# A change to a kernel

A Trainium2 kernel in raw Bass. Each change is traced through the code before it is run; then its result is given, and at the end why.

## The inputs

From the reference program:

~~~python
kernel_name = 'mk_adaln_d1_jaxref_r8_4c14a4'
~~~

The reference program's inputs, by name, type and shape:

~~~text
L0_attn_x: float32 [8, 256, 128]
L0_attn_w_down_q: float32 [64, 128]
L0_attn_w_down_kv: float32 [64, 128]
L0_attn_w_up_q: float32 [1024, 64]
L0_attn_w_up_k: float32 [1024, 64]
L0_attn_w_up_v: float32 [1024, 64]
L0_attn_w_out: float32 [128, 1024]
L0_attn_ln_scale: float32 [128]
L0_attn_ln_bias: float32 [128]
L0_ffn_gate_w: float32 [64, 128]
L0_ffn_gate_bias: float32 [64]
L0_ffn_eg_w: float32 [64, 64, 128]
L0_ffn_eu_w: float32 [64, 64, 128]
L0_ffn_ed_w: float32 [64, 128, 64]
L0_ffn_sg_w: float32 [128, 128]
L0_ffn_su_w: float32 [128, 128]
L0_ffn_sd_w: float32 [128, 128]
L0_c: float32 [8, 128]
L0_wmod: float32 [128, 768]
~~~

## The kernel

This version passes the check below. Parts that the changes do not touch are left out, as marked.

~~~python
from contextlib import ExitStack
from itertools import count
import numpy as np
import concourse.bass as bass
from concourse import mybir
F32 = mybir.dt.float32
F32R = mybir.dt.float32r
ALU = mybir.AluOpType
ACT = mybir.ActivationFunctionType
AX = mybir.AxisListType
ds = bass.ds
P = 128
B, SEQ, D = 8, 256, 128
T = B * SEQ
NT = T // P
CH = 512
NCH = T // CH
H, DH, DL = 16, 64, 64
NP = H // 2
E, INTER, K_EXP = 64, 64, 6
G, K_GRP = 8, 4
NPAIR = 1 + E // 2
WCOL = 512
WVAL = 384
LN_EPS = 1e-5
QK_SCALE = DH ** -0.5
TAKEN = -3e38
FILLER = -2e38
SWAP = [i ^ 1 for i in range(32)]
def bcast(ap, axis, n):
    return ap.unsqueeze(axis).to_broadcast([*ap.shape[:axis], n, *ap.shape[axis:]])
def wait(eng, sem, value):
    if isinstance(value, int) and value <= 0:
        return
    eng.wait_ge(sem, value)
def chunks(eng):
    yield 0
    with eng.Fori(1, NCH - 1) as c:
        yield c
    yield NCH - 1
def batches(eng):
    yield 0
    yield 1
    with eng.Fori(2, B - 1) as b:
        yield b
    yield B - 1
def steps(eng):
    for b in batches(eng):
        for j in range(NP):
            yield b * NP + j, b, j
def later(b, j, by):
    if j + by < 0:
        return None if isinstance(b, int) and b == 0 else (b - 1, j + by + NP)
    if j + by >= NP:
        return None if isinstance(b, int) and b == B - 1 else (b + 1, j + by - NP)
    return b, j + by
def behind(b, by):
    return not isinstance(b, int) or b >= by
def pairs(eng):
    yield 0, 0, 1
    yield 1, 1, 2
    with eng.Fori(1, (NPAIR - 1) // 2) as i:
        yield 2 * i, 0, i + 1
        yield 2 * i + 1, 1, i + 2
    yield NPAIR - 1, 0, None
def adaln_kernel(nc, io, out):
    ctx = ExitStack()
    with ctx:
        attn_mem, ahead_mem, moe_mem = ExitStack(), ExitStack(), ExitStack()
        def sb(name, shape, dt=F32, where=ctx):
            return where.enter_context(nc.sbuf_tensor(name, shape, dt))
        def sem(name):
            return ctx.enter_context(nc.semaphore(name))
        x_sb = sb("x_sb", [P, NT, D])
        mod = sb("mod", [P, B, 6, D])
# ... lines 76 to 78 left out
        w_raw = [sb(f"w_raw{i}", [P, WCOL]) for i in range(2)]
        w_hi = [sb(f"w_hi{i}", [P, WCOL], F32R) for i in range(2)]
# ... lines 81 to 106 left out
        with attn_mem:
            def asb(name, shape, dt=F32, where=attn_mem):
                return sb(name, shape, dt, where)
            cq = asb("cq", [P, T], F32R)
            ckv = asb("ckv", [P, T], F32R)
            ckv_tok = asb("ckv_tok", [P, NT, DL])
            w_up_hi = asb("w_up_hi", [P, 2, H * DH], F32R)
            w_up_lo = asb("w_up_lo", [P, 2, H * DH], F32R)
            w_vo = asb("w_vo", [P, NP, D])
            h0 = asb("h0", [P, NT, D])
            hT = asb("hT", [P, CH])
            hn = asb("hn", [P, 4, D])
            rope = asb("rope", [P, 2, SEQ])
            w_down = asb("w_down", [P, 2, 2 * DL])
            ln_col = asb("ln_col", [P, 2])
            with ahead_mem:
                w_up = asb("w_up", [P, 2, H * DH], where=ahead_mem)
                wv_diag = asb("wv_diag", [P, NP, P], where=ahead_mem)
                wo_t = asb("wo_t", [P, NP, D], where=ahead_mem)
                c_t = asb("c_t", [P, B], where=ahead_mem)
                c_rep = asb("c_rep", [P, B, P], where=ahead_mem)
                w_mod = asb("w_mod", [P, 6 * D], where=ahead_mem)
                gate_sign = asb("gate_sign", [P, B, D], where=ahead_mem)
                gate_size = asb("gate_size", [P, B, D], where=ahead_mem)
            scaled = [asb(f"scaled{i}", [P, CH]) for i in range(2)]
            swapped = [asb(f"swapped{i}", [P, CH]) for i in range(2)]
            qk = [asb(f"qk{i}", [P, CH]) for i in range(4)]
            row_max = [asb(f"row_max{i}", [P, 4]) for i in range(2)]
            neg_max = [asb(f"neg_max{i}", [P, 4]) for i in range(2)]
            row_sum = [asb(f"row_sum{i}", [P, 4]) for i in range(2)]
            inv_sum = [asb(f"inv_sum{i}", [P, 4]) for i in range(2)]
            probs = [asb(f"probs{i}", [P, 4, SEQ]) for i in range(2)]
            probs_t = [asb(f"probs_t{i}", [P, 2, CH]) for i in range(2)]
# ... lines 140 to 143 left out
            def msb(name, shape, dt=F32):
                return sb(name, shape, dt, moe_mem)
            silu_g = [msb(f"silu_g{i}", [P, CH]) for i in range(4)]
            h_u = [msb(f"h_u{i}", [P, CH]) for i in range(4)]
            h_e = [msb(f"h_e{i}", [P, CH]) for i in range(4)]
            h_hi = [msb(f"h_hi{i}", [P, CH], F32R) for i in range(4)]
            h_lo = [msb(f"h_lo{i}", [P, CH], F32R) for i in range(4)]
            y_t = [msb(f"y_t{i}", [P, CH]) for i in range(2)]
            y = [msb(f"y{i}", [P, 4, D]) for i in range(2)]
        ps = ctx.enter_context(nc.psum_tensor("ps", [P, 8, CH], F32))
        hT_ps, tok_ps = ps[:, 2, :], ps[:, 5, :]
        lat_ps = [ps[:, 3 + i, :] for i in range(2)]
        up_ps = [ps[:, i, :] for i in range(2)]
        s_ps = ps[:, 2:4, :].rearrange("p h (c k) -> p (h c) k", c=2)
        t_ps = [ps[:, 4 + i, :] for i in range(2)]
        o_ps = ps[:, 6, :]
        f_ps = ps[:, 7, 0:2 * D]
        side_ps = ps[:, 6, SEQ:2 * SEQ]
        acc = [ps[:, 4 + i, :] for i in range(4)]
        def ring(u, c, r):
            return ps[:, (3 * c + r) % 4, :]
        in_names = ("x", "c_t", "w_mod", "w_down", "w_up", "wv_diag", "wo_t", "ln_col", "rope",
                    "ident", "gate_w", "gate_b")
        in_x = [sem(f"in_x{c}") for c in range(NCH)]
        in_s = {n: sem("in_" + n) for n in in_names[1:]}
        in_w = [sem("in_w_even"), sem("in_w_odd")]
        (c_silu, c_spread, mod_mm, mod_copied, mod_one, w_up_split_hi, w_up_split,
         wvo_mm, wvo_ready) = map(sem, (
            "c_silu", "c_spread", "mod_mm", "mod_copied", "mod_one", "w_up_split_hi", "w_up_split",
            "wvo_mm", "wvo_ready"))
# ... lines 174 to 184 left out
        half_ready, sign_ready, size_ready, gate_ready = map(sem, (
            "half_ready", "sign_ready", "size_ready", "gate_ready"))
# ... lines 187 to 204 left out
        def _(sp):
            sp.dma_start(c_t[:, :], io["c_t"]).then_inc(in_s["c_t"], 16)
            sp.dma_start(w_mod[:, :], io["w_mod"]).then_inc(in_s["w_mod"], 16)
            xv = io["x"].rearrange("(c t p) d -> c p t d", c=NCH, p=P)
            for c in range(NCH):
                sp.dma_start(x_sb[:, 4 * c:4 * c + 4, :], xv[c]).then_inc(in_x[c], 16)
            for name, tile in (("ident", ident), ("ln_col", ln_col), ("w_down", w_down), ("w_up", w_up),
                               ("rope", rope), ("wv_diag", wv_diag), ("wo_t", wo_t),
                               ("gate_w", gate_w)):
                t = tile[(slice(None),) * len(tile.shape)]
                sp.dma_start(t, io[name]).then_inc(in_s[name], 16)
            sp.dma_start(gate_b[:, :], io["gate_b"].to_broadcast([P, E])).then_inc(in_s["gate_b"], 16)
            for p, par, _ in pairs(sp):
                wait(sp, w_split, p - 1)
                sp.dma_start(w_raw[par][:, :], io["w_pairs"][ds(p, 1)].rearrange("o p n -> (o p) n")
                             ).then_inc(in_w[par], 16)
            ov = out.rearrange("(c t p) d -> c p t d", c=NCH, p=P)
            for c in range(NCH):
# ... lines 223 to 226 left out
        def _(pe):
            pe.wait_ge(c_spread, 1)
            pe.wait_ge(in_s["w_mod"], 16)
            for b in range(B):
                mm = pe.matmul(ps[:, b // 2, (b % 2) * 2 * D:(b % 2 + 1) * 2 * D], c_rep[:, b, :],
                               w_mod[:, 0:2 * D], start=True, stop=True)
                if b % 2:
                    mm.then_inc(mod_mm, 1)
            def other_rows(batches):
                for b in batches:
                    if b >= 4:
                        pe.wait_ge(mod_copied, b + 1)
                    pe.matmul(ps[:, 4 + b % 4, :], c_rep[:, b, :], w_mod[:, 2 * D:6 * D], start=True,
                              stop=True).then_inc(mod_mm, 1)
            other_rows(range(4))
            pe.wait_ge(in_s["ident"], 16)
            pe.wait_ge(in_s["w_down"], 16)
            pe.wait_ge(mod_copied, B // 2)
            def project(n, b, j):
                wait(pe, swap_ready, n - 1)
                for half, lat in ((0, cq), (1, ckv)):
                    for w in (w_up_hi, w_up_lo):
                        mm = pe.matmul(up_ps[j % 2][:, half * SEQ:(half + 1) * SEQ],
                                       w[:, half, j * P:(j + 1) * P], lat[:, ds(b * SEQ, SEQ)],
                                       start=(w is w_up_hi), stop=(w is w_up_lo))
                mm.then_inc(up_mm, 1)
            for c in chunks(pe):
                if isinstance(c, int) and c == NCH - 1:
                    pe.wait_ge(cq_ready, 1)
                    pe.wait_ge(ckv_ready, 1)
                    pe.wait_ge(w_up_split, 4)
                    for n in range(3):
                        project(n, 0, n)
                pe.wait_ge(hn_ready, 4 * c + 4)
                for k in range(4):
                    mm = pe.transpose(hT_ps[:, k * P:(k + 1) * P], hn[:, k, :], ident[:, :])
                mm.then_inc(hT_mm, 1)
                if isinstance(c, int) and c == 0:
                    other_rows(range(4, B))
                pe.wait_ge(hT_ready, c + 1)
                if isinstance(c, int) and c == 0:
                    pe.wait_ge(mod_copied, B // 2 + 6)
                wait(pe, cq_ready, c)
                wait(pe, ckv_ready, c)
                wait(pe, ckvt_ready, c)
                pe.matmul(lat_ps[0], w_down[:, 0, :], hT[:, :], start=True, stop=True)
                pe.matmul(lat_ps[1], w_down[:, 1, :], hT[:, :], start=True, stop=True)
                for k in range(4):
                    mm = pe.matmul(tok_ps[:, k * DL:(k + 1) * DL], hT[:, k * P:(k + 1) * P],
                                   w_down[:, 1, 0:DL], start=True, stop=True)
                mm.then_inc(lat_mm, 1)
                if isinstance(c, int) and c == 0:
                    pe.wait_ge(in_s["wv_diag"], 16)
                    pe.wait_ge(in_s["wo_t"], 16)
                    pe.wait_ge(mod_copied, B // 2 + B)
                    for j in range(NP):
                        mm = pe.matmul(ps[:, 6 + j // 4, (j % 4) * D:(j % 4 + 1) * D],
                                       wv_diag[:, j, :], wo_t[:, j, :], start=True, stop=True)
                    mm.then_inc(wvo_mm, 1)
            pe.wait_ge(cq_ready, NCH)
            pe.wait_ge(ckv_ready, NCH)
            pe.wait_ge(ckvt_ready, NCH)
            pe.wait_ge(wvo_ready, 1)
            def score(n, b, j):
                pe.wait_ge(qk_ready, n + 1)
                for h in range(2):
                    wait(pe, exp_done, 4 * n - 2 + 2 * h)
                    r = slice(DH * h, DH * (h + 1))
                    for qh in range(2):
                        mm = pe.matmul(s_ps[:, 2 * h + qh, :], qk[j % 4][r, qh * P:(qh + 1) * P],
                                       qk[j % 4][r, SEQ:2 * SEQ], start=True, stop=True)
                    mm.then_inc(s_mm, 1)
            def turn(n, b, j):
                for h in range(2):
                    pe.wait_ge((probs0_ready, probs1_ready)[h], 2 * n + 2 if h == 0 else n + 1)
                    wait(pe, (t0_copied, t1_copied)[h], n)
                    for kh in range(2):
                        for qh in range(2):
                            at = kh * SEQ + qh * P
                            mm = pe.transpose(t_ps[h][:, at:at + P],
                                              probs[j % 2][:, 2 * h + qh, kh * P:(kh + 1) * P], ident[:, :])
                    mm.then_inc(t_mm, 1)
            def mix(n, b, j):
                pe.wait_ge(t0_copied, n + 1)
                pe.wait_ge(t1_copied, n + 1)
                pe.wait_ge(kv_ready, b + 1)
                wait(pe, mix_ready, n)
                for kh in range(2):
                    for h in range(2):
                        mm = pe.matmul(o_ps[DL * h:DL * (h + 1), 0:SEQ], kv_now[:, kh, :],
                                       probs_t[j % 2][:, h, kh * SEQ:(kh + 1) * SEQ],
                                       start=(kh == 0), stop=(kh == 1))
                mm.then_inc(pv_mm, 1)
            def finish(n, b, j):
                pe.wait_ge(mix_ready, n + 1)
                if j == 0:
                    wait(pe, fin_copied, b)
                for qh in range(2):
                    mm = pe.matmul(f_ps[:, qh * D:(qh + 1) * D], mix_t[j % 2][:, qh * P:(qh + 1) * P],
                                   w_vo[:, j, :], start=(j == 0 and qh == 0), stop=(j == NP - 1),
                                   skip_group_check=True)
                mm.then_inc(fin_mm, 1)
            def h2_turn(b):
                pe.wait_ge(h2_ready, b + 1)
                for k in range(2):
                    mm = pe.transpose(side_ps[:, k * P:(k + 1) * P], h2_now[:, k, :], ident[:, :])
                mm.then_inc(h2t_mm, 1)
            def route(b):
                pe.wait_ge(h2t_ready, b + 1)
                for k in range(2):
                    mm = pe.matmul(side_ps[:, k * E:(k + 1) * E], h2t_now[:, k * P:(k + 1) * P],
                                   gate_w[:, :], start=True, stop=True)
                mm.then_inc(logit_mm, 1)
            def comb_turn(b, to):
                pe.wait_ge(comb2_ready, b + 1)
                for k in range(2):
                    mm = pe.transpose(to[:, k * P:(k + 1) * P], comb_2[:, k, :], ident[:, :])
                mm.then_inc(combt_mm, 1)
            score(0, 0, 0)
            pe.wait_ge(in_s["gate_w"], 16)
            for n, b, j in steps(pe):
                side = None
# ... lines 349 to 369 left out
            route(B - 2)
            def product(bank, w, par, cols, c, first=True, last=True):
                for a, x, k in ((w_hi, h2_hi, 0), (w_hi, h2_lo, 1), (w_lo, h2_hi, 2)):
                    mm = pe.matmul(bank, a[par][:, cols], x[:, c * CH:(c + 1) * CH],
                                   start=(k == 0), stop=(k == 2))
                return mm
            def down(u, c, par, first, last):
                pe.wait_ge(hlo_ready, u + 1)
                wcols = slice(256, 384)
                for a, x, k in ((w_hi, h_hi, 0), (w_hi, h_lo, 1), (w_lo, h_hi, 2)):
                    mm = pe.matmul(acc[c], a[par][:, wcols], x[c][:, :], start=(first and k == 0),
                                   stop=(last and k == 2), skip_group_check=True)
                mm.then_inc(down_mm, 1)
            pe.wait_ge(ones_ready, 2)
            for p, par, _ in pairs(pe):
                shared = isinstance(p, int) and p == 0
                pe.wait_ge(w_split, p + 1)
                for c in range(NCH):
                    u = p * NCH + c
                    wait(pe, he_ready, u - 1)
                    if shared:
                        pe.wait_ge(h2lo_ready, 2 * c + 2)
                    product(ring(u, c, 0), None, par, slice(0, 128), c).then_inc(gate_mm, 1)
                    if shared and c == 2:
                        pe.wait_ge(exp_ready, B - 1)
# ... lines 395 to 397 left out
                    wait(pe, silu_ready, u)
                    product(ring(u, c, 1), None, par, slice(128, 256), c).then_inc(upx_mm, 1)
                    wait(pe, hu_ready, u)
                    if isinstance(p, int) and p == 1:
                        pe.wait_ge(combs_ready, 2 * c + 2)
                    right = ones[:, :] if shared else comb_s[:, c * CH:(c + 1) * CH]
                    pe.matmul(ring(u, c, 2), w_hi[par][:, 384:512], right, start=True,
                              stop=True).then_inc(sel_mm, 1)
                    if shared and c < 2:
                        continue
# ... lines 408 to 415 left out
                    if shared and c == 2:
                        pe.wait_ge(t1_copied, B * NP)
                    down(u - 2, (c - 2) % 4, par if c >= 2 else 1 - par,
                         isinstance(p, int) and u - 2 < NCH, False)
            U = NPAIR * NCH
# ... lines 421 to 429 left out
        def _(dve):
            word = count()
            def wait_by_memset(sem, value):
                dve.wait_ge(sem, value)
                at = next(word) % P
                dve.memset(unused[:, at:at + 1], 0.0)
            def layernorm_stats(src, k0, st, ag, rs, done, tiles=4):
                for k in range(tiles):
                    dve.bn_stats(stats[:, k0 + k, :], src(k)).then_inc(st, 1)
                wait_by_memset(st, tiles * done + tiles)
                for k in range(tiles):
                    dve.bn_aggr(mv[:, k0 + k, :], stats[:, k0 + k, :]).then_inc(ag, 1)
                dve.wait_ge(ag, tiles * done + tiles)
                dve.tensor_scalar(var_eps[:, k0:k0 + tiles], mv[:, k0:k0 + tiles, 1], LN_EPS, None,
                                  ALU.add).then_inc(rs[0], 1)
            def normalise(dst, src, k0, rs, done, ready, tiles=4):
                dve.wait_ge(rs[1], done + 1)
                for k in range(tiles):
                    dve.tensor_scalar(dst(k), src(k), mv[:, k0 + k, 0:1], rstd[:, k0 + k:k0 + k + 1],
                                      ALU.subtract, ALU.mult).then_inc(ready, 1)
            dve.wait_ge(c_silu, 1)
            dve.tensor_copy(c_rep[:, :, :], c_t[:, :].unsqueeze(2).to_broadcast([P, B, P])
                            ).then_inc(c_spread, 1)
            def one_more(batches, row, copied):
                dve.wait_ge(mod_copied, copied)
                dve.tensor_scalar(mod[:, batches, row, :], mod[:, batches, row, :], 1.0, None, ALU.add
                                  ).then_inc(mod_one, 1)
            def latent_low(c):
                for bank, lat, hi, ready in ((0, cq, cq_hi, cq_ready), (1, ckv, ckv_hi, ckv_ready)):
                    dve.wait_ge(hi, c + 1)
                    dve.tensor_tensor(lat[DL:P, ds(c * CH, CH)], lat_ps[bank][DL:P, :],
                                      lat[DL:P, ds(c * CH, CH)], ALU.subtract).then_inc(ready, 1)
            def x_tile(c, k):
                return x_sb[:, ds(c * 4 + k, 1), :]
            def h0_tile(c, k):
                return h0[:, ds(c * 4 + k, 1), :]
            def stats_a(c):
                layernorm_stats(lambda k: x_tile(c, k), 0, st_a, ag_a, rs_a, c)
            def rotate(n, b, j):
                dve.wait_ge(up_mm, n + 1)
                wait(dve, qk_ready, n - 1)
                dve.tensor_tensor(scaled[j % 2][:, :].rearrange("p (a t) -> p a t", a=2),
                                  up_ps[j % 2].rearrange("p (a t) -> p a t", a=2),
                                  bcast(rope[:, 0, :], 1, 2), ALU.mult).then_inc(scaled_ready, 1)
                dve.stream_shuffle(swapped[j % 2][:, :], up_ps[j % 2], SWAP).then_inc(swap_ready, 1)
            dve.wait_ge(in_x[0], 16)
            stats_a(0)
            for c in chunks(dve):
                if isinstance(c, int) and c == NCH - 1:
                    dve.wait_ge(in_s["rope"], 16)
                    for n in range(3):
                        rotate(n, 0, n)
                normalise(lambda k: h0_tile(c, k), lambda k: x_tile(c, k), 0, rs_a, c, nm_a)
                if isinstance(c, int) and c == 0:
                    one_more(slice(0, 2), 1, 1)
                    dve.wait_ge(mod_one, 1)
                dve.wait_ge(nm_a, 4 * c + 4)
                h0c = h0[:, ds(c * 4, 4), :].rearrange("p (b t) d -> p b t d", t=2)
                dve.tensor_tensor(h0c, h0c, bcast(mod[:, ds(c * 2, 2), 1, :], 2, 2), ALU.mult
                                  ).then_inc(ml_a, 1)
                dve.wait_ge(ml_a, c + 1)
                dve.tensor_tensor(h0c, h0c, bcast(mod[:, ds(c * 2, 2), 0, :], 2, 2), ALU.add
                                  ).then_inc(h0_ready, 1)
                wait_by_memset(h0_ready, c + 1)
                layernorm_stats(lambda k: h0_tile(c, k), 4, st_b, ag_b, rs_b, c)
                if isinstance(c, int) and c == 0:
                    for k in range(1, NCH):
                        dve.wait_ge(in_x[k], 16)
                if not (isinstance(c, int) and c > 0):
                    stats_a(c + 1)
                wait(dve, hT_mm, c)
                normalise(lambda k: hn[:, k:k + 1, :], lambda k: h0_tile(c, k), 4, rs_b, c, hn_ready)
                if isinstance(c, int) and c == 0:
                    one_more(slice(2, B), 1, B // 2)
                    dve.wait_ge(mod_one, 2)
                else:
                    latent_low(c - 1)
            one_more(slice(0, B), 4, B // 2 + B)
            for i, a in enumerate((2, 5)):
                gate = mod[:, :, a, :]
                dve.tensor_scalar(gate_sign[:, :, :], gate, 0.0, 0.5, ALU.is_ge, ALU.subtract
                                  ).then_inc(sign_ready, 1)
                dve.wait_ge(sign_ready, i + 1)
                dve.scalar_tensor_tensor(gate_size[:, :, :], gate, 4.0, gate_sign[:, :, :], ALU.mult,
                                         ALU.mult).then_inc(size_ready, 1)
                dve.wait_ge(size_ready, i + 1)
                dve.scalar_tensor_tensor(gate, gate_size[:, :, :], 0.5, gate_sign[:, :, :], ALU.max,
                                         ALU.mult).then_inc(gate_ready, 1)
                dve.wait_ge(gate_ready, i + 1)
            dve.wait_ge(in_w[0], 16)
            dve.tensor_copy(w_hi[0][:, :], w_raw[0][:, :]).then_inc(w_rounded, 1)
            latent_low(NCH - 1)
            def maximum(n, b, j):
                for h in range(2):
                    rows = slice(2 * h, 2 * h + 2)
                    dve.wait_ge(s_mm, 2 * n + h + 1)
                    dve.tensor_reduce(row_max[j % 2][:, rows], s_ps[:, rows, :], AX.X, ALU.max
                                      ).then_inc(max_ready, 1)
                    dve.wait_ge(max_ready, 2 * n + h + 1)
                    dve.tensor_scalar(neg_max[j % 2][:, rows], row_max[j % 2][:, rows], -QK_SCALE, None,
                                      ALU.mult).then_inc(neg_ready, 1)
            def invert(n, b, j):
                dve.wait_ge(exp_done, 4 * n + 4)
                dve.reciprocal(inv_sum[j % 2][:, :], row_sum[j % 2][:, :]).then_inc(inv_ready, 1)
                dve.wait_ge(inv_ready, n + 1)
                for i in range(2):
                    dve.tensor_scalar(probs[j % 2][:, i, :], probs[j % 2][:, i, :],
                                      inv_sum[j % 2][:, i:i + 1], None, ALU.mult).then_inc(probs0_ready, 1)
            def output(b):
                dve.wait_ge(fin_mm, NP * b + NP)
                dve.wait_ge(x2_ready, b + 1)
                dve.tensor_tensor(att_y[:, :, :], f_ps.rearrange("p (t d) -> p t d", t=2),
                                  h0[:, ds(b * 2, 2), :], ALU.add).then_inc(fin_copied, 1)
            def h2_stats(b):
                wait_by_memset(x2_ready, b + 2)
                layernorm_stats(lambda k: x_sb[:, ds(2 * b + k, 1), :], 8, st_c, ag_c, rs_c, b, 2)
            def h2_scale(b):
                wait(dve, h2t_mm, b)
                normalise(lambda k: h2_now[:, k:k + 1, :], lambda k: x_sb[:, ds(2 * b + k, 1), :],
                          8, rs_c, b, nm_c, 2)
            def h2_shift(b):
                dve.wait_ge(nm_c, 2 * b + 2)
                dve.tensor_tensor(h2_now[:, :, :], h2_now[:, :, :],
                                  mod[:, ds(b, 1), 4, :].to_broadcast([P, 2, D]), ALU.mult
                                  ).then_inc(ml_c, 1)
                dve.wait_ge(ml_c, b + 1)
                dve.tensor_tensor(h2_now[:, :, :], h2_now[:, :, :],
                                  mod[:, ds(b, 1), 3, :].to_broadcast([P, 2, D]), ALU.add
                                  ).then_inc(h2_ready, 1)
            sc = scores[:, :, 0:E]
            by_group = sc.rearrange("p t (g e) -> p t g e", g=G)
            def group_scores(b):
                dve.wait_ge(exp_ready, b + 1)
                dve.tensor_scalar(sc, sc, 1.0, None, ALU.add).then_inc(plus_ready, 1)
                dve.wait_ge(plus_ready, b + 1)
                dve.reciprocal(sc, sc).then_inc(sig_ready, 1)
                dve.wait_ge(sig_ready, b + 1)
                dve.tensor_tensor(sc, sc, bcast(gate_b[:, :], 1, 2), ALU.add).then_inc(sc_ready, 1)
                dve.wait_ge(sc_ready, b + 1)
                dve.tensor_reduce(grp[:, :, 0:G], by_group, AX.X, ALU.max).then_inc(gm_ready, 1)
            def take(picked, top, of, n, keep, found, cleared, taken, b):
                for k in range(2):
                    dve.max(top[:, k, :], of[:, k, 0:n]).then_inc(found, 1)
                dve.wait_ge(found, 2 * b + 2)
                dve.memset(top[:, :, keep:8], FILLER).then_inc(cleared, 1)
                wait_by_memset(cleared, b + 1)
                for k in range(2):
                    dve.match_replace(picked[:, k, :], top[:, k, :], of[:, k, :], TAKEN
                                      ).then_inc(taken, 1)
            def choose_groups(b):
                wait_by_memset(gm_ready, b + 1)
                take(grp_chosen, grp_top, grp, G, K_GRP, gtop, gtop_set, gpick, b)
            def mask_groups(b):
                dve.wait_ge(gpick, 2 * b + 2)
                dve.tensor_scalar(grp_mask[:, :, :], grp_chosen[:, :, 0:G], TAKEN, None, ALU.is_equal
                                  ).then_inc(gmask_ready, 1)
                dve.wait_ge(gmask_ready, b + 1)
                dve.tensor_tensor(by_group, by_group,
                                  grp_mask[:, :, :].unsqueeze(3).to_broadcast([P, 2, G, E // G]),
                                  ALU.mult).then_inc(masked_ready, 1)
            def choose_experts(b):
                wait_by_memset(masked_ready, b + 1)
                take(chosen, exp_top, scores, E, K_EXP, etop, etop_set, epick, b)
            def weights_sum(b):
                dve.wait_ge(epick, 2 * b + 2)
                dve.scalar_tensor_tensor(comb[:, :, :], chosen[:, :, 0:E], TAKEN, sc, ALU.is_equal,
                                         ALU.mult).then_inc(comb_ready, 1)
                dve.wait_ge(comb_ready, b + 1)
                dve.tensor_reduce(comb_sum[:, :], comb[:, :, :], AX.X, ALU.add).then_inc(csum_ready, 1)
                dve.wait_ge(csum_ready, b + 1)
                dve.tensor_scalar(comb_sum[:, :], comb_sum[:, :], 1e-8, None, ALU.add).then_inc(ceps, 1)
                dve.wait_ge(ceps, b + 1)
                dve.reciprocal(comb_inv[:, :], comb_sum[:, :]).then_inc(cinv, 1)
            def expert_weights(b):
                dve.wait_ge(cinv, b + 1)
                wait(dve, combt_mm, b)
                for half in range(2):
                    ins = dve.tensor_tensor(comb_2[:, :, half * E:(half + 1) * E], comb[:, :, :],
                                            comb_inv[:, :].unsqueeze(2).to_broadcast([P, 2, E]),
                                            ALU.mult)
                ins.then_inc(comb2_ready, 1)
            def comb_low(b):
                dve.wait_ge(comb_hi, b + 1)
                cs = comb_s[E:P, ds(b * SEQ, SEQ)]
                dve.tensor_tensor(cs, combt_now[E:P, :], cs, ALU.subtract).then_inc(combs_ready, 1)
            maximum(0, 0, 0)
            invert(0, 0, 0)
            dve.wait_ge(in_s["gate_b"], 16)
            dve.wait_ge(filler_ready, 3)
            for n, b, j in steps(dve):
                if later(b, j, 1):
                    maximum(n + 1, *later(b, j, 1))
                for stage, when, by in ((group_scores, 0, 2), (choose_groups, 1, 2),
                                        (mask_groups, 2, 2), (choose_experts, 3, 2),
                                        (weights_sum, 4, 2), (expert_weights, 5, 2),
                                        (h2_shift, 6, 1), (comb_low, 7, 2)):
                    if j == when and behind(b, by):
                        stage(b - by)
                for stage, by in ((rotate, 3), (invert, 1)):
                    if later(b, j, by):
                        stage(n + by, *later(b, j, by))
                for stage, when, by in ((output, 1, 1), (h2_stats, 3, 1), (h2_scale, 5, 1)):
# ... lines 632 to 637 left out
            def round_weights(par, value):
                dve.wait_ge(in_w[par], value)
                dve.tensor_copy(w_hi[par][:, :], w_raw[par][:, :]).then_inc(w_rounded, 1)
            for p, par, loads in pairs(dve):
                for c in range(NCH):
# ... lines 643 to 667 left out
            for c in range(NCH):
                dve.wait_ge(y_mm, c + 1)
                wait(dve, stored, 16 * (c - 1))
                dve.tensor_tensor(y[c % 2][:, :, :].rearrange("p (b t) d -> p b t d", t=2),
                                  ps[:, c, :].rearrange("p (b t d) -> p b t d", t=2, d=D),
                                  bcast(mod[:, 2 * c:2 * c + 2, 5, :], 2, 2), ALU.mult
                                  ).then_inc(y_gated, 1)
                dve.wait_ge(y_gated, c + 1)
# ... lines 676 to 678 left out
        def _(act):
            act.wait_ge(in_s["c_t"], 16)
            act.activation(c_t[:, :], c_t[:, :], ACT.Silu).then_inc(c_silu, 1)
            for k in range(B // 2):
                act.wait_ge(mod_mm, k + 1)
                act.copy(mod[:, 2 * k:2 * k + 2, 0:2, :].rearrange("p b a d -> p b (a d)"),
                         ps[:, k, :].rearrange("p (b d) -> p b d", b=2)).then_inc(mod_copied, 1)
            def other_rows(batches):
                for b in batches:
                    act.wait_ge(mod_mm, B // 2 + b + 1)
                    act.copy(mod[:, b, 2:6, :].rearrange("p a d -> p (a d)"), ps[:, 4 + b % 4, :]
                             ).then_inc(mod_copied, 1)
            act.wait_ge(in_s["w_up"], 16)
            act.copy(w_up_hi[:, :, :], w_up[:, :, :]).then_inc(w_up_split_hi, 1)
            other_rows(range(4))
            act.wait_ge(in_s["ln_col"], 16)
            for c in chunks(act):
                act.wait_ge(hT_mm, c + 1)
                wait(act, lat_mm, c)
                act.activation(hT[:, :], hT_ps, ACT.Identity, bias=ln_col[:, 1:2],
                               scale=ln_col[:, 0:1]).then_inc(hT_ready, 1)
                if isinstance(c, int) and c == 0:
                    other_rows(range(4, B))
                act.wait_ge(lat_mm, c + 1)
                act.copy(cq[:, ds(c * CH, CH)], lat_ps[0]).then_inc(cq_hi, 1)
                act.copy(ckv[:, ds(c * CH, CH)], lat_ps[1]).then_inc(ckv_hi, 1)
                act.copy(ckv_tok[:, ds(c * 4, 4), :], tok_ps[:, 0:4 * DL].rearrange(
                    "p (t d) -> p t d", t=4)).then_inc(ckvt_ready, 1)
                if isinstance(c, int) and c == 0:
                    act.wait_ge(wvo_mm, 1)
                    act.copy(w_vo[:, :, :], ps[:, 6:8, :].rearrange("p a (b d) -> p (a b) d", d=D)
                             ).then_inc(wvo_ready, 1)
            def exponent(n, b, j):
                wait(act, t_mm, 2 * (n - 1))
                wait(act, inv_ready, n - 1)
                for i in range(4):
                    if i % 2 == 0:
                        act.wait_ge(neg_ready, 2 * n + i // 2 + 1)
                    act.activation(probs[j % 2][:, i, :], s_ps[:, i, :], ACT.Exp,
                                   bias=neg_max[j % 2][:, i:i + 1], scale=QK_SCALE,
                                   accum_out=row_sum[j % 2][:, i:i + 1]).then_inc(exp_done, 1)
            def copy_turned(n, b, j):
                wait(act, pv_mm, n - 1)
                for h in range(2):
                    act.wait_ge(t_mm, 2 * n + 1 + h)
                    act.copy(probs_t[j % 2][:, h, :], t_ps[h]).then_inc((t0_copied, t1_copied)[h], 1)
            def copy_mix(n, b, j):
                act.wait_ge(pv_mm, n + 1)
                wait(act, fin_mm, n - 1)
                act.copy(mix_t[j % 2][:, :], o_ps[:, 0:SEQ]).then_inc(mix_ready, 1)
            def copy_h2t(b):
                act.wait_ge(h2t_mm, b + 1)
                wait(act, logit_mm, b)
                wait(act, h2lo_ready, b)
                act.copy(h2t_now[:, :], side_ps).then_inc(h2t_ready, 1)
            def h2_high(b):
                act.wait_ge(h2t_ready, b + 1)
                act.copy(h2_hi[:, ds(b * SEQ, SEQ)], h2t_now[:, :]).then_inc(h2hi_ready, 1)
            def logit_exp(b):
                act.wait_ge(logit_mm, b + 1)
                wait(act, comb2_ready, b)
                act.activation(scores[:, :, 0:E], side_ps[:, 0:2 * E].rearrange("p (t e) -> p t e", e=E),
                               ACT.Exp, scale=-1.0).then_inc(exp_ready, 1)
            def latents_now(n, b):
                wait(act, pv_mm, n)
                act.copy(kv_now[:, :, :], ckv_tok[:, ds(b * 2, 2), :]).then_inc(kv_ready, 1)
            def copy_combt(b, of):
                act.wait_ge(combt_mm, b + 1)
                wait(act, combs_ready, b)
                act.copy(combt_now[:, :], of).then_inc(combt_ready, 1)
            def comb_high(b):
                act.wait_ge(combt_ready, b + 1)
                act.copy(comb_s[:, ds(b * SEQ, SEQ)], combt_now[:, :]).then_inc(comb_hi, 1)
            exponent(0, 0, 0)
            for n, b, j in steps(act):
# ... lines 754 to 772 left out
            def silu(u, c):
                act.wait_ge(gate_mm, u + 1)
                wait(act, hu_ready, u - 3)
                act.activation(silu_g[c][:, :], ring(u, c, 0), ACT.Silu).then_inc(silu_ready, 1)
            def split_high(u, c):
                act.wait_ge(he_ready, u + 1)
                wait(act, down_mm, u - 3)
                act.copy(h_hi[c][:, :], h_e[c][:, :]).then_inc(hhi_ready, 1)
            for p, par, _ in pairs(act):
                first = isinstance(p, int) and p == 0
# ... lines 783 to 797 left out
            for c in range(NCH):
                act.wait_ge(down_mm, (NPAIR - 1) * NCH + c + 1)
                wait(act, y_mm, c - 1)
                act.copy(y_t[c % 2][:, :], acc[c]).then_inc(yt_ready, 1)
        @block.gpsimd
        def _(pool):
# ... lines 804 to 812 left out
            def inverse_root(rs, k0, done, tiles=4):
                pool.wait_ge(rs[0], done + 1)
                at = slice(k0, k0 + tiles)
                pool.tensor_tensor(rstd[:, at], var_eps[:, at], minus_half[:, 0:tiles], ALU.pow
                                   ).then_inc(rs[1], 1)
            def up_low(piece):
                at = (slice(None), piece // 2, slice((piece % 2) * CH, (piece % 2 + 1) * CH))
                pool.tensor_tensor(w_up_lo[at], w_up[at], w_up_hi[at], ALU.subtract
                                   ).then_inc(w_up_split, 1)
            def rotate(n, b, j):
                pool.wait_ge(swap_ready, n + 1)
                sw = swapped[j % 2][:, :].rearrange("p (a t) -> p a t", a=2)
                pool.tensor_tensor(sw, sw, bcast(rope[:, 1, :], 1, 2), ALU.mult).then_inc(sin_done, 1)
                pool.wait_ge(scaled_ready, n + 1)
                pool.wait_ge(sin_done, n + 1)
                wait(pool, s_mm, 2 * (n - 3))
                pool.tensor_tensor(qk[j % 4][:, :], scaled[j % 2][:, :], swapped[j % 2][:, :], ALU.add
                                   ).then_inc(qk_ready, 1)
            inverse_root(rs_a, 0, 0)
            pool.wait_ge(w_up_split_hi, 1)
            up_low(0)
            inverse_root(rs_b, 4, 0)
            for c in range(1, NCH):
                inverse_root(rs_a, 0, c)
                up_low(c)
                if c == NCH - 1:
                    pool.wait_ge(in_s["rope"], 16)
                    for n in range(3):
                        rotate(n, 0, n)
                inverse_root(rs_b, 4, c)
            def normalise(n, b, j):
                pool.wait_ge(inv_ready, n + 1)
                pool.tensor_tensor(probs[j % 2][:, 2:4, :], probs[j % 2][:, 2:4, :],
                                   inv_sum[j % 2][:, 2:4].unsqueeze(2).to_broadcast([P, 2, SEQ]), ALU.mult
                                   ).then_inc(probs1_ready, 1)
            def residual(b):
                pool.wait_ge(gate_ready, 1)
                pool.wait_ge(fin_copied, b + 1)
                pool.tensor_tensor(att_y[:, :, :], att_y[:, :, :],
                                   mod[:, ds(b, 1), 2, :].to_broadcast([P, 2, D]), ALU.mult
                                   ).then_inc(gated, 1)
                pool.wait_ge(gated, b + 1)
                pool.tensor_tensor(x_sb[:, ds(b * 2, 2), :], att_y[:, :, :], x_sb[:, ds(b * 2, 2), :],
                                   ALU.add).then_inc(x2_ready, 1)
            def h2_low(b):
                pool.wait_ge(h2hi_ready, b + 1)
                cols = ds(b * SEQ, SEQ)
                pool.tensor_tensor(h2_lo[:, cols], h2t_now[:, :], h2_hi[:, cols], ALU.subtract
                                   ).then_inc(h2lo_ready, 1)
            def weights_low(p, par):
                pool.wait_ge(w_rounded, p + 1)
                pool.tensor_tensor(w_lo[par][:, 0:WVAL], w_raw[par][:, 0:WVAL], w_hi[par][:, 0:WVAL],
                                   ALU.subtract).then_inc(w_split, 1)
            weights_low(0, 0)
            normalise(0, 0, 0)
            for n, b, j in steps(pool):
                for stage, by in ((rotate, 3), (normalise, 1)):
                    at = later(b, j, by)
                    if at:
                        stage(n + by, *at)
                if j == 2 and behind(b, 1):
                    residual(b - 1)
                if j == 4 and behind(b, 1):
                    inverse_root(rs_c, 8, b - 1, 2)
                if j == 0 and behind(b, 2):
                    h2_low(b - 2)
            residual(B - 1)
            h2_low(B - 2)
            inverse_root(rs_c, 8, B - 1, 2)
            def split_low(u, c):
                pool.wait_ge(hhi_ready, u + 1)
                wait(pool, down_mm, u - 3)
                pool.tensor_tensor(h_lo[c][:, :], h_e[c][:, :], h_hi[c][:, :], ALU.subtract
                                   ).then_inc(hlo_ready, 1)
            for p, par, loads in pairs(pool):
                for c in range(NCH):
                    if isinstance(p, int) and p == 0 and c == 2:
                        h2_low(B - 1)
                    split_low(p * NCH + c, c)
                    if c == 1 and loads is not None:
                        weights_low(p + 1, 1 - par)
def rope_tables():
    inv = 1.0 / 10000.0 ** (np.arange(0, DH, 2, dtype=np.float32) / DH)
    f = np.outer(np.arange(SEQ, dtype=np.float32), inv)
    cos = np.concatenate([np.cos(f), np.cos(f)], -1)[:, ::2]
    sin = np.concatenate([np.sin(f), np.sin(f)], -1)[:, ::2]
    feat = np.arange(P) % DH
    sign = np.where(feat % 2 == 0, -1.0, 1.0).astype(np.float32)
    return np.stack([cos[:, feat // 2].T, sin[:, feat // 2].T * sign[:, None]], 1).astype(np.float32)
def kernel(**inputs):
# ... lines 903 to 939 left out
    for name, v in f.items():
        v = np.ascontiguousarray(v)
        arrays["in_" + name] = v
        io[name] = nc.dram_tensor("in_" + name, v.shape, F32, kind="ExternalInput").ap()
    out = nc.dram_tensor("out_0", (T, D), F32, kind="ExternalOutput").ap()
# ... lines 945 to 948 left out
~~~

## The check

Each version is built for the chip and then run in the instruction-level simulator with its race detector on. The run must end, and the outputs must be finite and agree with the reference within bounds. A version can fail by a data race, a semaphore race, a deadlock, NaN or inf, wrong values, a read of memory that it has not written, or a refusal by the build. The simulator fills memory that was never written with NaN and refuses most reads of bytes that still belong to an earlier tile. The race detector takes semaphore waits and drains, with what follows from them, as order. Queue order serves between TensorE's matmuls and transposes, except in the row-tile case below; on another engine it does not order a compute instruction's write after an earlier compute instruction's read, whatever the distance. It also counts as data races, when nothing orders them, two engines on one PSUM bank and 32-partition quadrant, reads included; two matmuls from different row tiles of one tiling mode into one bank and quadrant; and two Pool instructions in which different Q7 cores both read or both write the same 16 partitions, the cores being counted from each operand's start partition. A wait on an engine's compute instruction covers its earlier compute instructions. Most reads of SBUF or PSUM bytes last written under another tensor's name are refused, padding included.

## Change 1, to the kernel above

~~~diff
--- before.py
+++ after.py
@@ -119,15 +119,15 @@
             rope = asb("rope", [P, 2, SEQ])
             w_down = asb("w_down", [P, 2, 2 * DL])
             ln_col = asb("ln_col", [P, 2])
+            wv_diag = asb("wv_diag", [P, NP, P])
+            wo_t = asb("wo_t", [P, NP, D])
+            gate_sign = asb("gate_sign", [P, B, D])
+            gate_size = asb("gate_size", [P, B, D])
             with ahead_mem:
                 w_up = asb("w_up", [P, 2, H * DH], where=ahead_mem)
-                wv_diag = asb("wv_diag", [P, NP, P], where=ahead_mem)
-                wo_t = asb("wo_t", [P, NP, D], where=ahead_mem)
                 c_t = asb("c_t", [P, B], where=ahead_mem)
                 c_rep = asb("c_rep", [P, B, P], where=ahead_mem)
                 w_mod = asb("w_mod", [P, 6 * D], where=ahead_mem)
-                gate_sign = asb("gate_sign", [P, B, D], where=ahead_mem)
-                gate_size = asb("gate_size", [P, B, D], where=ahead_mem)
             scaled = [asb(f"scaled{i}", [P, CH]) for i in range(2)]
             swapped = [asb(f"swapped{i}", [P, CH]) for i in range(2)]
             qk = [asb(f"qk{i}", [P, CH]) for i in range(4)]
@@ -152,6 +152,7 @@
             y = [msb(f"y{i}", [P, 4, D]) for i in range(2)]
         ps = ctx.enter_context(nc.psum_tensor("ps", [P, 8, CH], F32))
         hT_ps, tok_ps = ps[:, 2, :], ps[:, 5, :]
+        rows_ps = [ps[:, i, :] for i in (4, 5, 6, 7, 0, 1, 6, 7)]
         lat_ps = [ps[:, 3 + i, :] for i in range(2)]
         up_ps = [ps[:, i, :] for i in range(2)]
         s_ps = ps[:, 2:4, :].rearrange("p h (c k) -> p (h c) k", c=2)
@@ -234,9 +235,9 @@
                     mm.then_inc(mod_mm, 1)
             def other_rows(batches):
                 for b in batches:
-                    if b >= 4:
+                    if b >= 6:
                         pe.wait_ge(mod_copied, b + 1)
-                    pe.matmul(ps[:, 4 + b % 4, :], c_rep[:, b, :], w_mod[:, 2 * D:6 * D], start=True,
+                    pe.matmul(rows_ps[b], c_rep[:, b, :], w_mod[:, 2 * D:6 * D], start=True,
                               stop=True).then_inc(mod_mm, 1)
             other_rows(range(4))
             pe.wait_ge(in_s["ident"], 16)
@@ -251,21 +252,17 @@
                                        start=(w is w_up_hi), stop=(w is w_up_lo))
                 mm.then_inc(up_mm, 1)
             for c in chunks(pe):
-                if isinstance(c, int) and c == NCH - 1:
-                    pe.wait_ge(cq_ready, 1)
-                    pe.wait_ge(ckv_ready, 1)
-                    pe.wait_ge(w_up_split, 4)
-                    for n in range(3):
-                        project(n, 0, n)
                 pe.wait_ge(hn_ready, 4 * c + 4)
                 for k in range(4):
                     mm = pe.transpose(hT_ps[:, k * P:(k + 1) * P], hn[:, k, :], ident[:, :])
                 mm.then_inc(hT_mm, 1)
-                if isinstance(c, int) and c == 0:
-                    other_rows(range(4, B))
+                if isinstance(c, int) and c == NCH - 1:
+                    pe.wait_ge(w_up_split, 4)
+                    for n in range(3):
+                        project(n, 0, n)
                 pe.wait_ge(hT_ready, c + 1)
                 if isinstance(c, int) and c == 0:
-                    pe.wait_ge(mod_copied, B // 2 + 6)
+                    pe.wait_ge(mod_copied, B // 2 + 2)
                 wait(pe, cq_ready, c)
                 wait(pe, ckv_ready, c)
                 wait(pe, ckvt_ready, c)
@@ -276,6 +273,8 @@
                                    w_down[:, 1, 0:DL], start=True, stop=True)
                 mm.then_inc(lat_mm, 1)
                 if isinstance(c, int) and c == 0:
+                    other_rows(range(4, B))
+                if isinstance(c, int) and c == NCH - 1:
                     pe.wait_ge(in_s["wv_diag"], 16)
                     pe.wait_ge(in_s["wo_t"], 16)
                     pe.wait_ge(mod_copied, B // 2 + B)
@@ -286,7 +285,6 @@
             pe.wait_ge(cq_ready, NCH)
             pe.wait_ge(ckv_ready, NCH)
             pe.wait_ge(ckvt_ready, NCH)
-            pe.wait_ge(wvo_ready, 1)
             def score(n, b, j):
                 pe.wait_ge(qk_ready, n + 1)
                 for h in range(2):
@@ -319,6 +317,8 @@
                 mm.then_inc(pv_mm, 1)
             def finish(n, b, j):
                 pe.wait_ge(mix_ready, n + 1)
+                if isinstance(b, int) and b == 0 and j == 0:
+                    pe.wait_ge(wvo_ready, 1)
                 if j == 0:
                     wait(pe, fin_copied, b)
                 for qh in range(2):
@@ -475,10 +475,6 @@
             dve.wait_ge(in_x[0], 16)
             stats_a(0)
             for c in chunks(dve):
-                if isinstance(c, int) and c == NCH - 1:
-                    dve.wait_ge(in_s["rope"], 16)
-                    for n in range(3):
-                        rotate(n, 0, n)
                 normalise(lambda k: h0_tile(c, k), lambda k: x_tile(c, k), 0, rs_a, c, nm_a)
                 if isinstance(c, int) and c == 0:
                     one_more(slice(0, 2), 1, 1)
@@ -504,21 +500,27 @@
                     dve.wait_ge(mod_one, 2)
                 else:
                     latent_low(c - 1)
-            one_more(slice(0, B), 4, B // 2 + B)
-            for i, a in enumerate((2, 5)):
+            dve.wait_ge(in_s["rope"], 16)
+            for n in range(3):
+                rotate(n, 0, n)
+            latent_low(NCH - 1)
+            def gates(j):
+                i = j // 3
+                a = (2, 5)[i]
                 gate = mod[:, :, a, :]
-                dve.tensor_scalar(gate_sign[:, :, :], gate, 0.0, 0.5, ALU.is_ge, ALU.subtract
-                                  ).then_inc(sign_ready, 1)
-                dve.wait_ge(sign_ready, i + 1)
-                dve.scalar_tensor_tensor(gate_size[:, :, :], gate, 4.0, gate_sign[:, :, :], ALU.mult,
-                                         ALU.mult).then_inc(size_ready, 1)
-                dve.wait_ge(size_ready, i + 1)
-                dve.scalar_tensor_tensor(gate, gate_size[:, :, :], 0.5, gate_sign[:, :, :], ALU.max,
-                                         ALU.mult).then_inc(gate_ready, 1)
-                dve.wait_ge(gate_ready, i + 1)
-            dve.wait_ge(in_w[0], 16)
-            dve.tensor_copy(w_hi[0][:, :], w_raw[0][:, :]).then_inc(w_rounded, 1)
-            latent_low(NCH - 1)
+                if j % 3 == 0:
+                    dve.wait_ge(mod_copied, B // 2 + B)
+                    dve.tensor_scalar(gate_sign[:, :, :], gate, 0.0, 0.5, ALU.is_ge, ALU.subtract
+                                      ).then_inc(sign_ready, 1)
+                elif j % 3 == 1:
+                    dve.wait_ge(sign_ready, i + 1)
+                    dve.scalar_tensor_tensor(gate_size[:, :, :], gate, 4.0, gate_sign[:, :, :],
+                                             ALU.mult, ALU.mult).then_inc(size_ready, 1)
+                else:
+                    dve.wait_ge(size_ready, i + 1)
+                    dve.scalar_tensor_tensor(gate, gate_size[:, :, :], 0.5, gate_sign[:, :, :],
+                                             ALU.max, ALU.mult).then_inc(gate_ready, 1)
+                    dve.wait_ge(gate_ready, i + 1)
             def maximum(n, b, j):
                 for h in range(2):
                     rows = slice(2 * h, 2 * h + 2)
@@ -619,6 +621,15 @@
             for n, b, j in steps(dve):
                 if later(b, j, 1):
                     maximum(n + 1, *later(b, j, 1))
+                if isinstance(b, int) and b == 0:
+                    if j < 6:
+                        gates(j)
+                    elif j == 6:
+                        one_more(slice(0, B), 4, B // 2 + B)
+                        dve.wait_ge(mod_one, 3)
+                    else:
+                        dve.wait_ge(in_w[0], 16)
+                        dve.tensor_copy(w_hi[0][:, :], w_raw[0][:, :]).then_inc(w_rounded, 1)
                 for stage, when, by in ((group_scores, 0, 2), (choose_groups, 1, 2),
                                         (mask_groups, 2, 2), (choose_experts, 3, 2),
                                         (weights_sum, 4, 2), (expert_weights, 5, 2),
@@ -686,7 +697,7 @@
             def other_rows(batches):
                 for b in batches:
                     act.wait_ge(mod_mm, B // 2 + b + 1)
-                    act.copy(mod[:, b, 2:6, :].rearrange("p a d -> p (a d)"), ps[:, 4 + b % 4, :]
+                    act.copy(mod[:, b, 2:6, :].rearrange("p a d -> p (a d)"), rows_ps[b]
                              ).then_inc(mod_copied, 1)
             act.wait_ge(in_s["w_up"], 16)
             act.copy(w_up_hi[:, :, :], w_up[:, :, :]).then_inc(w_up_split_hi, 1)
@@ -697,14 +708,14 @@
                 wait(act, lat_mm, c)
                 act.activation(hT[:, :], hT_ps, ACT.Identity, bias=ln_col[:, 1:2],
                                scale=ln_col[:, 0:1]).then_inc(hT_ready, 1)
-                if isinstance(c, int) and c == 0:
-                    other_rows(range(4, B))
                 act.wait_ge(lat_mm, c + 1)
                 act.copy(cq[:, ds(c * CH, CH)], lat_ps[0]).then_inc(cq_hi, 1)
                 act.copy(ckv[:, ds(c * CH, CH)], lat_ps[1]).then_inc(ckv_hi, 1)
                 act.copy(ckv_tok[:, ds(c * 4, 4), :], tok_ps[:, 0:4 * DL].rearrange(
                     "p (t d) -> p t d", t=4)).then_inc(ckvt_ready, 1)
                 if isinstance(c, int) and c == 0:
+                    other_rows(range(4, B))
+                if isinstance(c, int) and c == NCH - 1:
                     act.wait_ge(wvo_mm, 1)
                     act.copy(w_vo[:, :, :], ps[:, 6:8, :].rearrange("p a (b d) -> p (a b) d", d=D)
                              ).then_inc(wvo_ready, 1)
@@ -829,17 +840,17 @@
                 pool.tensor_tensor(qk[j % 4][:, :], scaled[j % 2][:, :], swapped[j % 2][:, :], ALU.add
                                    ).then_inc(qk_ready, 1)
             inverse_root(rs_a, 0, 0)
-            pool.wait_ge(w_up_split_hi, 1)
-            up_low(0)
             inverse_root(rs_b, 4, 0)
             for c in range(1, NCH):
                 inverse_root(rs_a, 0, c)
+                if c == 1:
+                    pool.wait_ge(w_up_split_hi, 1)
+                    up_low(0)
                 up_low(c)
-                if c == NCH - 1:
-                    pool.wait_ge(in_s["rope"], 16)
-                    for n in range(3):
-                        rotate(n, 0, n)
                 inverse_root(rs_b, 4, c)
+            pool.wait_ge(in_s["rope"], 16)
+            for n in range(3):
+                rotate(n, 0, n)
             def normalise(n, b, j):
                 pool.wait_ge(inv_ready, n + 1)
                 pool.tensor_tensor(probs[j % 2][:, 2:4, :], probs[j % 2][:, 2:4, :],
@@ -863,13 +874,14 @@
                 pool.wait_ge(w_rounded, p + 1)
                 pool.tensor_tensor(w_lo[par][:, 0:WVAL], w_raw[par][:, 0:WVAL], w_hi[par][:, 0:WVAL],
                                    ALU.subtract).then_inc(w_split, 1)
-            weights_low(0, 0)
             normalise(0, 0, 0)
             for n, b, j in steps(pool):
                 for stage, by in ((rotate, 3), (normalise, 1)):
                     at = later(b, j, by)
                     if at:
                         stage(n + by, *at)
+                if j == NP - 1 and isinstance(b, int) and b == 0:
+                    weights_low(0, 0)
                 if j == 2 and behind(b, 1):
                     residual(b - 1)
                 if j == 4 and behind(b, 1):
~~~

### Trace

1. The diff in order.
- Memory: `wv_diag`, `wo_t`, `gate_sign`, `gate_size` (4 KiB each) move from `ahead_mem` to `attn_mem`. `w_up`, `c_t`, `c_rep`, `w_mod` stay overlaid.
- `rows_ps`: banks 4, 5, 6, 7, 0, 1, 6, 7 for b = 0..7; PE and ACT `other_rows` use it, and the PE wait starts at b = 6.
- PE: `project(0..2)` goes after the last chunk's transposes, without its `cq_ready`/`ckv_ready` waits; rows 4..7 go after chunk 0's `lat_mm`; the `mod_copied` wait before chunk 0's latents drops from 10 to 6; the `wvo` matmuls move to chunk 3; the `wvo_ready` wait moves into `finish`.
- DVE: the first three `rotate` calls go after the chunk loop, before `latent_low(3)`; gates, row 4's `one_more` and the rounding of `w_hi[0]` move into batch 0's steps.
- ACT: rows 4..7 after `ckvt_ready`; `w_vo` copied in chunk 3.
- Pool: `up_low(0)` moves into c = 1, `rotate` after the loop, `weights_low(0, 0)` into step 7.

2. Space and overlay. The attention region grows by 16 KiB. Printed attention tensors come to about 55 + 16 + 32 KiB, and the printed resident ones (`x_sb` 8, `mod` 24, `w_raw` and `w_hi` 8) leave ample room; some resident declarations are left out (partly left out: kernel). The Trainium skill gives about 208 KiB usable per partition, so a shortage is unlikely.
The overlay now holds `w_up` 8192 + `c_t` 32 + `c_rep` 4096 + `w_mod` 3072 = 15392 bytes. Over it lie `scaled` and `swapped` (8192), then `qk` (8192), which ends at 16384. The statistics and `probs` are no longer in it. The moved tensors begin about 55 KiB into the region, beyond the 48 KiB of printed MoE tensors.

3. Can `rotate` write `scaled` or `swapped` while `w_up` is still read? Its readers are ACT's `w_up_hi` copy and Pool's `up_low`. DVE waits `up_mm, n + 1`; PE issues `project(0)` only after `pe.wait_ge(w_up_split, 4)`. Pool issues pieces 0 and 1 at c = 1, 2 at c = 2, 3 at c = 3, four in all, after `w_up_split_hi`. Both readers are covered.
Can `qk` overwrite `c_rep` or `w_mod` under rows 4..7? Pool waits `swap_ready`, which follows `up_mm`, and that PE instruction comes after every `other_rows` matmul in PE's order. The wait covers earlier PE instructions. Ordered.

4. PSUM for the rows. Banks 0 and 1 held the first modulation products; PE waits `mod_copied, B // 2` = 4 before the chunks, so b = 4 and 5 are free to write. For b = 6 the wait is 7 = 4 + copies of b = 0, 1, 2, so bank 6 is free; b = 7 waits 8, which includes b = 3 in bank 7.
The lowered wait is 6 = 4 + b 0 and 1, hence banks 4 and 5 are read out before `lat_ps[1]` and `tok_ps`. Bank 3 is free since 4. Banks 6 and 7 are different banks.

5. Does `project(0)` in chunk 3 collide with ACT's reads of rows 4 and 5 in banks 0 and 1? ACT copies them in chunk 0, before chunk 1's activation. PE waited `hT_ready` 2 in chunk 1 and 3 in chunk 2. Those waits cover the earlier ACT copies.
The removed `cq_ready`/`ckv_ready` waits of 1 need a replacement: chunk 2's `wait(pe, cq_ready, c)` and its `ckv_ready` twin require 2. Batch 0 reads columns 0..255, finished with chunk 0.
`project(2)` reuses bank 0 after `swap_ready` 1; that shuffle follows the `scaled` read on DVE, so both reads are covered.

6. Is there a cycle around chunk 3? DVE finishes `hn_ready` 16 and `latent_low(2)`. PE transposes, issues projects 0 and 1, then waits `swap_ready` 1. DVE's `rotate(0)` needs only `up_mm` 1 and rope, so it runs. Project 2 follows and gives `up_mm` 3.
DVE's `rotate(2)` also needs `qk_ready` 1; Pool has left its loop, because its last `inverse_root(rs_b, 4, 3)` was already needed for `hn_ready`. Pool's `rotate(0)` needs `swap_ready` 1 and `scaled_ready` 1. PE goes on to `hT_ready` 4 and `lat_mm` 4; ACT gives `cq_hi` 4; `latent_low(3)` completes. No engine waits on a successor.
In chunk 0, ACT's rows 4..7 wait `mod_mm` 9..12, which PE issues right after `lat_mm` 1; PE's waits of 7 and 8 are met by ACT's earlier `other_rows(range(4))`. Pool's `inverse_root(rs_b, 4, 0)` precedes anything blocked on chunk 1.

7. `w_vo`. PE's chunk-3 wait `mod_copied, 12` covers the reads of rows 6 and 7 before banks 6 and 7 are rewritten. `wv_diag` and `wo_t` are no longer overlaid, so reading them after `rotate` began is sound.
ACT copies both banks out after the chunk's latents. With the early `wvo_ready` wait gone, does `mix(0)` write `o_ps` in bank 6 too soon? It waits `t0_copied` 1, and ACT's `copy_turned(0)` comes after the `w_vo` copy on ACT, so the copy is covered. `f_ps` in bank 7 and the read of `w_vo` are first in `finish(0, 0, 0)`, behind `wvo_ready`; the leading b values are Python integers, so the test holds. Scores use banks 2 and 3, freed by `hT_ready` 4 and `cq_ready` 4; turns use banks 4 and 5, freed by `ckv_ready` 4 and `ckvt_ready` 4.

8. Gates in batch 0. j = 0 waits `mod_copied` 12 and writes `gate_sign`; j = 1 waits `sign_ready` 1; j = 2 waits `size_ready` 1, writes row 2, waits `gate_ready` 1. j = 3 rewrites `gate_sign`: its readers at j = 1 and 2 are covered by that wait. j = 4 and 5 repeat with 2. The in-place write of the gate follows reads covered by `size_ready`.
Pool's `residual(0)` runs at b = 1 behind `gate_ready` 1. Row 4 gets its one at j = 6, `mod_one` reaches 3 and is waited for; the first `h2_shift` is at b = 1, j = 6. Row 3 is covered by `mod_copied` 12. Row 5 is used only at the end.

9. Weights. DVE at step 7 waits `in_w[0]` 16 and raises `w_rounded`; SP's p = 2 load waits `w_split` 1, so no other load into `in_w[0]` can meet that value. Pool's step 7 runs `rotate(10)` and `normalise(8)` first; DVE supplies both after the copy, without waiting on `w_split`. Pool then finds `w_rounded` 1. PE needs `w_split` 1 only in the MoE part. No cycle.

10. Weighing: no race, starvation or unwritten read is found. The riskiest new access is `project(0)` on bank 0 after rows 4 and 5 took banks 0 and 1, closed by chunk 1's `pe.wait_ge(hT_ready, c + 1)`; next is `mix(0)` on bank 6, closed by `pe.wait_ge(t0_copied, n + 1)`. The residual doubt lies in the left-out lines. The forecast is a pass.

Verdict before the run: it passes the check (chance of passing: 87 in 100).

### Result

The version passed the check.

## Why change 1 passed

A near version failed with a data race:

~~~text
RaceCondition: Single-core race (core 0)
WRITE(qk0) without proper synchronization with prior op READ(wv_diag) which is PE instruction #69, but this WRITE is only synchronized with PE instructions through #54.
Prior Instruction I-206 :  PE Matmult wait:S[mod_copied]>=12 out=[dt.float32@ps_set+3072:[[4096, 128], [1, 128]]] in=[dt.float32@wo_t_set:[[1024, 128], [1, 128]], dt.float32@wv_diag_set:[[1024, 128], [1, 128]]] start_tensor_calc=True stop_tensor_calc=True tile_size=(128, 128) tile_position=(0, 0) 
[cut]
~~~

From that version to this one:

~~~diff
--- before.py
+++ after.py
@@ -120,10 +120,10 @@
             w_down = asb("w_down", [P, 2, 2 * DL])
             ln_col = asb("ln_col", [P, 2])
+            wv_diag = asb("wv_diag", [P, NP, P])
+            wo_t = asb("wo_t", [P, NP, D])
             gate_sign = asb("gate_sign", [P, B, D])
             gate_size = asb("gate_size", [P, B, D])
             with ahead_mem:
                 w_up = asb("w_up", [P, 2, H * DH], where=ahead_mem)
-                wv_diag = asb("wv_diag", [P, NP, P], where=ahead_mem)
-                wo_t = asb("wo_t", [P, NP, D], where=ahead_mem)
                 c_t = asb("c_t", [P, B], where=ahead_mem)
                 c_rep = asb("c_rep", [P, B, P], where=ahead_mem)
~~~

The riskiest spot is the late read of `wv_diag` and `wo_t`. This change moves the `wvo` matmuls from chunk 0 to chunk 3, behind `project(0)` to `project(2)` on PE. Pool's `rotate(0)` writes `qk[0]` once `swap_ready` and `scaled_ready` are met; both follow `up_mm` 1, so they cover PE only up to `project(0)`.

In the near version both tensors still stood in `ahead_mem`: `w_up` at 0..8191, `wv_diag` at 8192..12287, `wo_t` at 12288..16383. `scaled` and `swapped` fill the first 8192 bytes after reuse, so `qk0` starts on `wv_diag`. The message says this: `WRITE(qk0)` against `READ(wv_diag)`, PE instruction #69, with PE known only through #54. That #54 is the end of `project(0)` is likely. I-206 writes `ps_set+3072`, bank 6, the first `wvo` product. `wo_t` lay under `qk2` and `qk3`; its half under `qk2` was exposed in the same way (not run), while `qk3` is first written by `rotate(3)`, whose `up_mm` 4 comes from a projection after the `wvo` matmuls on PE.

`wv_diag = asb("wv_diag", [P, NP, P])` and its `wo_t` twin, outside `ahead_mem`, keep those bytes from reuse by the attention tensors. In the starting kernel the overlay was safe because the matmuls preceded `project(0)` on PE, so the same wait covered them. The rule, from the check's text, is that a wait on an engine's compute instruction covers that instruction and the engine's earlier compute instructions, not later ones.

On a chip. No chip run of this version is shown, and a pass in the simulator leaves that open.

The trace in hindsight. Step 7 decided the case: "`wv_diag` and `wo_t` are no longer overlaid, so reading them after `rotate` began is sound"; step 2 supplied the layout, with 15392 bytes in the overlay and `qk` ending at 16384. Step 10 ranked `project(0)` on bank 0 and `mix(0)` on bank 6 above this access, though the near version broke on the access closed in step 7. The pass settles for the simulator the space doubt of step 2, which rested partly on left-out declarations, and the bank 0, 1 and 6 reuse of steps 5 and 7. Steps 7 and 9 also leaned on the left-out order of PE's and ACT's calls inside `steps`, which the run bears out.

To carry over. When a read is moved later past the instruction whose semaphore guards reuse of its bytes, check whether its operand still shares addresses with a later tensor; that wait does not cover instructions issued after the one it signals.
